# A change to a kernel

A Trainium2 kernel in raw Bass. Each change is traced through the code before it is run; then its result is given, and at the end why.

## The inputs

The reference program's inputs, by name, type and shape:

~~~text
x: float32 [128, 64, 1024]
itok_B_3_7: int32 [128]
itok_B_4_50: int32 [128]
L0_cond_A: float32 [8, 1024, 16]
L0_cond_B: float32 [8, 16, 1024]
L0_attn_bv_q: float32 [4, 256]
L0_attn_bv_k: float32 [4, 256]
L0_attn_bv_v: float32 [4, 256]
L0_cond2_A: float32 [64, 1024, 16]
L0_cond2_B: float32 [64, 16, 1024]
L0_ffn_W_res: float32 [16, 1024]
L0_ffn_W_pre: float32 [4, 1024]
L0_ffn_W_post: float32 [4, 1024]
L0_ffn_H_res_base: float32 [4, 4]
L0_ffn_H_pre_base: float32 [4]
L0_ffn_H_post_base: float32 [4]
L0_ffn_gate: float32 [1]
L0_ffn_W_branch: float32 [256, 256]
~~~

## The kernel

This version passes the check below. Parts that the changes do not touch are left out, as marked.

~~~python
from contextlib import ExitStack
import concourse.bass as bass
from concourse import mybir
ALU = mybir.AluOpType
ACT = mybir.ActivationFunctionType
AX = mybir.AxisListType.X
F32 = mybir.dt.float32
I32 = mybir.dt.int32
U32 = mybir.dt.uint32
P = 128
B, T, D = 128, 64, 1024
H, HD, R = 4, 256, 16
NA1, NA2 = 8, 64
NPAIR = B // 2
NGRP = NPAIR // 4
NBODY = NGRP // 2
NCH = D // P
NLG = 24 + R
TAU = 0.1
EPS = 1.1920929e-07
SCALE = 4.0 * float(HD) ** -0.5
CP = 16
NCHAIN = 2
NBATCH = NPAIR // (CP * NCHAIN)
HALF = 50
PER_BODY = 24
BPB = NBODY // NBATCH
C_ID, C_SEL, C_MQ, C_MR, C_M8, C_M4, C_CAU, C_EYE = 0, 128, 192, 194, 196, 204, 208, 272
NCON = 288
def program(nc, io):
    with ExitStack() as ctx:
        def sb(name, shape, dt=F32):
            return ctx.enter_context(nc.sbuf_tensor(name, shape, dt))
        def sem(name, n=None):
            if n is None:
                return ctx.enter_context(nc.semaphore(name))
            return [ctx.enter_context(nc.semaphore(f"{name}{i}")) for i in range(n)]
        tab_m = nc.dram_tensor("tab_m", [NA1 * R, H * R], F32).ap()
        tab_c = nc.dram_tensor("tab_c", [NA1 * R * NA2, H * R], F32).ap()
        tab_lg = nc.dram_tensor("tab_lg", [NA2 * R, NLG], F32).ap()
        tab_av = nc.dram_tensor("tab_av", [NA1 * R, D], F32).ap()
        tab_t2 = nc.dram_tensor("tab_t2", [NA2, P, HD], F32).ap()
# ... lines 43 to 64 left out
        brow = sb("brow", [P, 2, 2, D])
        bt = sb("bt", [P, 2, 2, NCH, P])
        cbuf = sb("cbuf", [P, 8192])
        a2_tab = cbuf[:, :]
        ut = cbuf[:, 0:4096].rearrange("p (u j c) -> p u j c", u=2, j=4)
        t2 = cbuf[:, 4096:8192].rearrange("p (u k c) -> p u k c", u=2, k=8)
        av = sb("av", [P, 2, D])
        soft = sb("soft", [P, 2, 4, H * T])
        prob = sb("prob", [P, 2, 4, H * T])
        c_stage = soft[:, :, :, :].rearrange("p u j c -> p (u j c)")
        obd = sb("obd", [P, 2, H * P])
        ubuf = sb("ubuf", [P, 2, H * P])
        mbd = sb("mbd", [P, 2, H, P])
        cbd = sb("cbd", [P, 2, H, 4 * R])
        lbd = sb("lbd", [P, 2, 4 * NLG])
        bn1 = sb("bn1", [P, 2, P])
# ... lines 81 to 98 left out
        ps = ctx.enter_context(nc.psum_tensor("ps", [P, 8, 512], F32))
# ... lines 100 to 104 left out
        wbr = ubuf[:, 1, :]
        bvt = sb("bvt", [H, 3, HD])
        bst = sb("bst", [H, 3, HD])
        bal = sb("bal", [H, 4])
        vqc = sb("vqc", [P, 2, 2, H])
        mst = mbd[:, 0, :, :]
        c24 = mbd[0:24, :, :, :].rearrange("p u h c -> p (u h c)")
        ws = av[:, :, :].rearrange("p u (j c) -> p u j c", j=H)
        eps_c = sb("eps_c", [P, 1])
        idx_av = sb("idx_av", [P, 2], U32)
        mout = cbd[:, 0, 0, :]
        lgs = prob[:, 0, :, :].rearrange("p j c -> p (j c)")
        lgo = prob[:, 1, :, :].rearrange("p j c -> p (j c)")
        in_con = sem("in_con"); in_ids = sem("in_ids"); in_a1 = sem("in_a1"); in_b2 = sem("in_b2")
        in_a2 = sem("in_a2"); in_w = sem("in_w"); in_bv = sem("in_bv"); in_h = sem("in_h")
        bind = sem("bind"); bind_t = sem("bind_t"); bind_c = sem("bind_c")
        a1_scaled = sem("a1_scaled"); vrow = sem("vrow"); avt_made = sem("avt_made")
        tm_mm = sem("tm_mm"); tm_mask = sem("tm_mask"); tm_made = sem("tm_made")
        tc_mm = sem("tc_mm"); tc_ev = sem("tc_ev"); tc_out = sem("tc_out")
        tl_mm = sem("tl_mm"); tl_ev = sem("tl_ev"); tl_t = sem("tl_t"); tl_ev2 = sem("tl_ev2")
        tw_mm = sem("tw_mm"); tw_ev = sem("tw_ev")
        tw_out = sem("tw_out", 2)
        tab_out = sem("tab_out"); tg_out = sem("tg_out"); gate_ok = sem("gate_ok")
        gexp = sem("gexp"); link_ok = sem("link_ok"); ix_ok = sem("ix_ok", 2)
        idx_ok = sem("idx_ok"); nx_ok = sem("nx_ok", 2); t2_copy = sem("t2_copy"); zeros_ok = sem("zeros_ok")
        x_in = sem("x_in", 4); b_in = sem("b_in", 2); rows_in = sem("rows_in", 2)
        wt_mm = sem("wt_mm", 2); wt_ok = sem("wt_ok", 2); cp_ok = sem("cp_ok", 2)
        xb_mm = sem("xb_mm", 2); bn_ok = sem("bn_ok", 2);
# ... lines 133 to 146 left out
        f_mm = sem("f_mm", 4); f_ok = sem("f_ok", 4); out_ok = sem("out_ok", 4)
        def bc(ap, axis, shape):
            return ap.unsqueeze(axis).broadcast_to(shape)
        block = ctx.enter_context(nc.Block())
        @block.sync
        def _(sp):
            sp.dma_start(ids[:, :], io["ids2"].unsqueeze(0)).then_inc(in_ids, 16)
            sp.dma_start(bvt[:, :, :], io["bv"].rearrange("k h c -> h k c")).then_inc(in_bv, 16)
            sp.dma_start(con[:, :], io["con"]).then_inc(in_con, 16)
            sp.dma_start(rowno[:, :], io["rowno"]).then_inc(in_con, 16)
            sp.dma_start(id1r[:, :], io["id1r"]).then_inc(in_con, 16)
            sp.dma_start(id2r[:, :], io["id2r"]).then_inc(in_con, 16)
            sp.dma_start(a1c, io["a1c"]).then_inc(in_a1, 16)
            sp.dma_start(a1t, io["a1t"]).then_inc(in_a1, 16)
            sp.dma_start(b2_tab.rearrange("p (i c) -> p i c", i=NA2),
                         io["b2g"].rearrange("i p c -> p i c")).then_inc(in_b2, 16)
            sp.dma_start(wct, io["wct"]).then_inc(in_w, 16)
            sp.dma_start(wbr.rearrange("p (k c) -> p k c", k=2),
                         io["w_branch"].rearrange("(k p) c -> p k c", p=P)).then_inc(in_w, 16)
            sp.dma_start(a2_tab, io["a2c"]).then_inc(in_a2, 16)
            for k, w in enumerate(("h_res", "h_pre", "h_post")):
                n0, n1 = (0, 16, 20, 24)[k:k + 2]
                sp.dma_start(base24[:, n0:n1], bass.AP(io[w].tensor, 0, [[0, P], [1, n1 - n0]])
                             ).then_inc(in_h, 16)
            sp.dma_start(gate[:, 0:1], bass.AP(io["gate"].tensor, 0, [[0, P], [1, 1]])
                         ).then_inc(in_h, 16)
            sp.dma_start(tab_t2[:, 0:H * R, :], io["a2t"]).then_inc(t2_copy, 16)
            sp.wait_ge(avt_made, 2)
            sp.dma_start(tab_av, a1t).then_inc(tab_out, 16)
            sp.wait_ge(tm_made, 1)
            sp.dma_start(tab_m, mout).then_inc(tab_out, 16)
            for k in range(2):
                sp.wait_ge(tc_ev, 8 * (k + 1))
                sp.dma_start(tab_c.rearrange("(p i) c -> p i c", p=P)[:, 32 * k:32 * k + 32, :],
                             c_stage.rearrange("p (i c) -> p i c", c=H * R)).then_inc(tc_out, 16)
                sp.wait_ge(tc_out, 16 * (k + 1))
            sp.wait_ge(tl_ev2, 8)
            sp.dma_start(tab_lg.rearrange("(k p) c -> p k c", p=P)[:, :, 0:24],
                         lgo[:, 0:8 * 24].rearrange("p (k c) -> p k c", c=24)).then_inc(tg_out, 16)
            sp.wait_ge(tl_ev, 3)
            gram = tab_lg.rearrange("(i k s r) c -> k s r i c", k=4, s=2, r=R)
            for k in range(4):
                for s in range(2):
                    p0 = (2 * k + s) * R
                    sp.dma_start(gram[k, s, :, :, 24:NLG],
                                 lgs[p0:p0 + R, 0:256].rearrange("p (i s c) -> p s i c", s=2, c=R)
                                 [:, s]).then_inc(tg_out, 16)
            sp.wait_ge(tc_mm, 16)
            def load_a(body, first=False):
                for u in range(2):
                    if not first:
                        sp.wait_ge(xb_mm[u], 2 * body)
                    for k in range(2):
                        sp.dma_start(xt[:, u, 2 * k:2 * k + 2, :],
                                     io["x"][bass.ds(((body * 2 + u) * 2 + k) * 2, 2)]
                                     .rearrange("n p c -> p n c")).then_inc(x_in[2 * u + k], 16)
            load_a(0, first=True)
# ... lines 204 to 206 left out
            def adapters(u, body):
                return [sp.value_load(ids[0:1, bass.ds((body * 2 + u) * 8 + q, 1)], min_val=0,
                                      max_val=NA2 - 1) for q in range(8)]
            def load_t2(u, i2):
                for q in range(8):
                    sp.dma_start(t2[:, u, q, :],
                                 tab_t2[bass.ds(i2[q], 1)].rearrange("i k c -> (i k) c")
                                 ).then_inc(t2_in[u], 16)
            def load_x(u, body, first=False):
                for k in range(2):
                    if not first:
                        sp.wait_ge(out_ok[2 * u + k], 16 * body)
                    sp.dma_start(xt[:, u, 2 * k:2 * k + 2, :],
                                 io["xrow"][bass.ds(((body * 2 + u) * 2 + k) * 2, 2)]
                                 .rearrange("n p c -> p n c")).then_inc(x_in[2 * u + k], 16)
            def store_c(u, body):
                for k in range(2):
                    for j in (2 * k, 2 * k + 1):
                        sp.wait_ge(f_ok[j], 4 * body + 2 * u + 2)
                    sp.dma_start(io["out"][bass.ds(((body * 2 + u) * 2 + k) * 2, 2)]
                                 .rearrange("n p c -> p n c"),
                                 xt[:, u, 2 * k:2 * k + 2, :]).then_inc(out_ok[2 * u + k], 16)
            for u in range(2):
                sp.wait_ge(xb_mm[u], 2 * NBODY)
                sp.wait_ge(tw_out[u], 16 * 16)
            sp.wait_ge(t2_copy, 16)
            sp.wait_ge(tw_mm, 32)
            for u in range(2):
                load_t2(u, adapters(u, 0))
                load_x(u, 0, first=True)
            with sp.Fori(0, NBODY - 1) as body:
# ... lines 238 to 247 left out
        def _(pe):
            pe.wait_ge(in_con, 64)
            pe.wait_ge(bind, 1)
            for w in range(2):
                for k in range(2):
                    mm = pe.transpose(ps[:, 0, (2 * w + k) * H:(2 * w + k + 1) * H],
                                      bst[:, w, k * P:(k + 1) * P], ident[0:H, 0:H])
            mm.then_inc(bind_t, 1)
            for h in range(H):
                mm = pe.matmul(ps[:, 1 + h // 2, (h % 2) * HD:(h % 2 + 1) * HD],
                               ident[0:H, h:h + 1].broadcast_to([H, P]), bst[:, 1, :],
                               start=True, stop=True)
            mm.then_inc(vrow, 1)
            pe.wait_ge(a1_scaled, 2)
            for h in range(H):
                for k in range(2):
                    c = (2 * h + k) * P
                    mm = pe.matmul(ps[:, 3, h * P:(h + 1) * P], a1qk[:, c:c + P], a1c[:, c:c + P],
                                   start=(k == 0), stop=(k == 1))
            mm.then_inc(tm_mm, 1)
            pe.wait_ge(in_b2, 16)
            b2v = b2_tab.rearrange("p (i k r) -> p i k r", i=NA2, k=NCH)
            n = 0
            for half in range(2):
                for h in range(H):
                    for s in range(2):
                        if n >= 4:
                            pe.wait_ge(tc_ev, n - 3)
                        for k in range(2):
                            c = 2 * h + k
                            mm = pe.matmul(ps[:, 4 + n % 4, 0:HD], a1v[:, c * P:(c + 1) * P],
                                           b2v[:, 32 * half + 16 * s:32 * half + 16 * s + 16, c, :],
                                           start=(k == 0), stop=(k == 1))
                        mm.then_inc(tc_mm, 1)
                        n += 1
            pe.wait_ge(in_w, 32)
# ... lines 284 to 286 left out
            for s in range(2):
                for c in range(NCH):
                    mm = pe.matmul(ps[0:24, s, :], wct[:, c * 24:(c + 1) * 24],
                                   a2_tab[:, c * D + s * 512:c * D + (s + 1) * 512],
                                   start=(c == 0), stop=(c == NCH - 1))
                mm.then_inc(tl_mm, 1)
            for i in range(8):
                for c in range(NCH):
                    for k in range(4):
                        a = a2_tab[:, c * D + (4 * i + k) * 2 * R:c * D + (4 * i + k + 1) * 2 * R]
                        mm = pe.matmul(ps[32 * k:32 * k + 32, 2, i * 2 * R:(i + 1) * 2 * R], a, a,
                                       start=(c == 0), stop=(c == NCH - 1))
            mm.then_inc(tl_mm, 1)
            pe.wait_ge(tl_ev, 2)
            for k in range(8):
                mm = pe.matmul(ps[:, 0, k * 24:(k + 1) * 24],
                               c24[:, k * P:(k + 1) * P], ident[0:24, 0:24],
                               start=True, stop=True)
            mm.then_inc(tl_t, 1)
            pe.wait_ge(tc_ev, 16)
            for g in range(8):
                for j in range(H):
# ... lines 309 to 311 left out
                    for k in range(2):
                        c = 2 * j + k
                        mm = pe.matmul(ps[:, 4 + j, 0:HD],
                                       a2_tab[:, c * D + g * P:c * D + (g + 1) * P],
                                       wbr[:, k * HD:(k + 1) * HD], start=(k == 0), stop=(k == 1))
                    mm.then_inc(tw_mm, 1)
            def turn_b(u, body, first=False):
                pe.wait_ge(b_in[u], 32 * (body + 1))
                for w in range(2):
                    for k in range(2):
                        if not (first and u == 0 and w == 0):
                            pe.wait_ge(wt_ok[k], 4 * body + 2 * u + w)
                        for c in range(4):
                            mm = pe.transpose(ps[:, k, c * P:(c + 1) * P],
                                              brow[:, u, w, (4 * k + c) * P:(4 * k + c + 1) * P],
                                              ident)
                        mm.then_inc(wt_mm[k], 1)
            def xb(u, w, body, first=False):
                if w == 0:
# ... lines 331 to 336 left out
                for c in range(NCH):
                    for j in range(4):
                        mm = pe.matmul(ps[32 * j:32 * j + 32, 2 + u, w * P:(w + 1) * P],
                                       bt[:, u, w, c, 32 * j:32 * j + 32],
                                       xt[:, u, j, c * P:(c + 1) * P],
                                       start=(c == 0), stop=(c == NCH - 1))
                mm.then_inc(xb_mm[u], 1)
            def turn(u, body):
                pe.wait_ge(bn_ok[u], 2 * body + 2)
                pe.transpose(ps[:, 2 + u, 256:384], btc[:, u, 0:P], ident)
            def query(u, body):
                pe.wait_ge(cp_ok[u], body + 1)
                pe.wait_ge(bd_ok[u], 3 * body + 1)
                for h in range(H):
                    mm = pe.matmul(ps[:, 2 + u, h * T:(h + 1) * T], mbd[:, u, h, :],
                                   btc[:, u, P:P + T], start=True, stop=True)
                mm.then_inc(q_mm[u], 1)
            def score(u, body, first=False):
                pe.wait_ge(q_ok[u], body + 1)
                if not (first and u == 0):
                    pe.wait_ge(s_min[1 - u], 2 * body + 2 * u)
                for j in range(4):
                    pe.matmul(ps[:, 4 + j, 0:H * T], btc[32 * j:32 * j + 32, u, 0:P],
                              qt[32 * j:32 * j + 32, u, :], start=True,
                              stop=True).then_inc(s_mm[u], 1)
            def attend(u, body):
                pe.wait_ge(p_ok[u], 2 * body + 2)
                pe.wait_ge(bt_ok[u], body + 1)
                for j in range(4):
                    pe.matmul(ps[32 * j:32 * j + 32, 2 + u, 0:H * T],
                              bn1[:, u, 32 * j:32 * j + 32], prob[:, u, j, :], start=True,
                              stop=True).then_inc(o_mm[u], 1)
            def cross(u, body):
                pe.wait_ge(obd_ok[u], body + 1)
                pe.wait_ge(oc_ok[u], body + 1)
                pe.wait_ge(bd_ok[u], 3 * body + 2)
                for h in range(H):
                    pe.matmul(ps[:, 2 + u, 256:320], obd[:, u, h * P:(h + 1) * P],
                              cbd[:, u, h, :], start=(h == 0), stop=False)
                pe.matmul(ps[:, 2 + u, 256:320], xb2[:, u, :], select, start=False,
                          stop=True).then_inc(c_mm[u], 1)
            def turn2(u, body):
                pe.wait_ge(b2_ok[u], body + 1)
                pe.wait_ge(u2_ok[u], body + 1)
                pe.transpose(ps[:, 2 + u, 320:448], bn2[:, u, :], ident).then_inc(b2t_mm[u], 1)
            def logit(u, body):
                pe.wait_ge(b2t_ok[u], body + 1)
                pe.wait_ge(bd_ok[u], 3 * body + 3)
                pe.matmul(ps[:, 2 + u, 0:4 * NLG], b2t[:, u, :], lbd[:, u, :], start=True,
                          stop=True).then_inc(lg_mm[u], 1)
            def slot(f, b, first=False):
                if f:
                    turn_b(*f, first)
                    xb(f[0], 0, f[1], first)
                if b:
                    attend(*b)
                if f:
                    xb(f[0], 1, f[1])
                if b:
                    cross(*b)
                if f:
                    turn(*f)
                    query(*f)
                if b:
                    turn2(*b)
                if f:
                    score(*f, first)
                if b:
                    logit(*b)
            def body_a(body, first=False, last=False):
                slot((1, body), (0, body), first)
                slot(None if last else (0, body + 1), (1, body))
# ... lines 409 to 416 left out
            def turn_u(u, k, body, first=False):
                for j in (2 * k, 2 * k + 1):
                    n = 4 * u + j
                    pe.wait_ge(u_ok[j % 2], 4 * body + n // 2 + 1)
                    if not (first and n < 2):
                        pe.wait_ge(ut_ok[j % 2], 4 * body + n // 2)
                    for h in range(H):
                        mm = pe.transpose(ps[:, j % 2, h * P:(h + 1) * P],
                                          ubuf[:, j % 2, h * P:(h + 1) * P], ident)
                    mm.then_inc(ut_mm[j % 2], 1)
            def final(u, half, body, first=False):
                if half == 0:
                    pe.wait_ge(t2_in[u], 128 * (body + 1))
                    pe.wait_ge(av_in[u], 16 * (body + 1))
                    pe.wait_ge(ob_ok[u], body + 1)
                for j in range(4):
                    if half == 0 and j < 2:
                        pe.wait_ge(ut_ok[0], 4 * body + 2 * u + j + 1)
                        pe.wait_ge(ut_ok[1], 4 * body + 2 * u + j + 1)
                    if not (first and u == 0 and half == 0):
                        pe.wait_ge(f_ok[j], 4 * body + 2 * u + half)
                    for h in range(2):
                        n = 2 * half + h
                        for q in range(2):
                            pe.matmul(ps[64 * q:64 * q + 64, 4 + j, h * HD:(h + 1) * HD],
                                      ut[:, u, j, n * P + 64 * q:n * P + 64 * q + 64],
                                      t2[:, u, 2 * j + q, :], start=(h == 0), stop=False,
                                      skip_group_check=True)
                for h in range(2):
                    n = 2 * half + h
                    for j in range(4):
                        rows = slice(32 * j, 32 * j + 32)
                        mm = pe.matmul(ps[:, 4 + j, h * HD:(h + 1) * HD],
                                       obd[rows, u, n * P:(n + 1) * P],
                                       av[rows, u, n * HD:(n + 1) * HD], start=False,
                                       stop=True, skip_group_check=True)
                        if h == 1:
                            mm.then_inc(f_mm[j], 1)
            def body_c(body, first=False, last=False):
                final(0, 0, body, first)
                turn_u(1, 0, body)
                final(0, 1, body)
                turn_u(1, 1, body)
                final(1, 0, body)
                if not last:
                    turn_u(0, 0, body + 1)
                final(1, 1, body)
                if not last:
                    turn_u(0, 1, body + 1)
            for u in range(2):
# ... lines 467 to 476 left out
        @block.scalar
        def _(act):
            act.preload_act_table_set("natural_log_exp_and_others")
            for n in range(16):
                act.wait_ge(tc_mm, n + 1)
                half, h, s = n // 8, (n // 2) % 4, n % 2
                if n == 8:
                    act.wait_ge(tc_out, 16)
                dst = c_stage.rearrange("p (i h r) -> p i h r", h=H, r=R)[:, 16 * s:16 * s + 16, h, :]
                act.activation(dst, ps[:, 4 + n % 4, 0:HD].rearrange("p (i r) -> p i r", r=R),
                               ACT.Copy).then_inc(tc_ev, 1)
            act.wait_ge(in_h, 64)
            act.activation(gate[:, 1:2], gate[:, 0:1], ACT.Abs).then_inc(gexp, 1)
            act.wait_ge(gexp, 1)
            act.activation(gate[:, 2:3], gate[:, 1:2], ACT.Exp, scale=-1.0).then_inc(gexp, 1)
            for s in range(2):
                act.wait_ge(tl_mm, s + 1)
                act.activation(c24[:, s * 512:(s + 1) * 512], ps[0:24, s, :], ACT.Copy
                               ).then_inc(tl_ev, 1)
            act.wait_ge(tl_mm, 3)
            act.activation(lgs[:, 0:256], ps[:, 2, 0:256], ACT.Copy).then_inc(tl_ev, 1)
            act.wait_ge(tl_t, 1)
            for k in range(8):
                act.activation(lgo[:, k * 24:(k + 1) * 24], ps[:, 0, k * 24:(k + 1) * 24],
                               ACT.Copy).then_inc(tl_ev2, 1)
            aw = tab_t2.rearrange("i (w j r) c -> w i j r c", w=2, j=H)[1]
            for g in range(8):
                if g >= 2:
                    act.wait_ge(tw_out[g % 2], 16 * 4 * (g // 2))
                for j in range(H):
                    act.wait_ge(tw_mm, 4 * g + j + 1)
                    act.activation(ws[:, g % 2, j, :], ps[:, 4 + j, 0:HD], ACT.Copy
                                   ).then_inc(tw_ev, 1)
                for j in range(H):
                    act.wait_ge(tw_ev, 4 * g + j + 1)
                    act.dma_start(aw[8 * g:8 * g + 8, j], ws[:, g % 2, j, :]
                                  ).then_inc(tw_out[g % 2], 16)
            def copy_b(u, w, body, first=False):
                act.wait_ge(wt_mm[0], 4 * body + 2 * u + w + 1)
                if not first:
                    act.wait_ge(xb_mm[u], 2 * body)
                act.activation(bt[:, u, w, 0:4, :], ps[:, 0, :].rearrange(
                    "p (k c) -> p k c", k=4), ACT.Copy).then_inc(wt_ok[0], 1)
            def turned(u, body, first=False):
                act.wait_ge(q_mm[u], body + 1)
                if not first:
                    act.wait_ge(o_mm[u], 4 * body)
                act.activation(bn1[:, u, :], ps[:, 2 + u, 256:384], ACT.Copy).then_inc(bt_ok[u], 1)
            def query(u, body):
                act.wait_ge(q_mm[u], body + 1)
                act.activation(qt[:, u, :], ps[:, 2 + u, 0:256], ACT.Copy).then_inc(q_ok[u], 1)
            def sigmoid(u, k, body):
                act.wait_ge(s_mm[u], 4 * body + 2 * k + 2)
                w = soft[:, u, 2 * k:2 * k + 2, :]
                e = 2 * body + k + 1
                act.activation(w, ps[:, 4 + 2 * k:6 + 2 * k, 0:H * T], ACT.Abs).then_inc(s_abs[u], 1)
                act.wait_ge(s_abs[u], e)
                act.activation(w, w, ACT.Exp, scale=-1.0).then_inc(s_e[u], 1)
                act.wait_ge(s_e[u], e)
                act.activation(w, w, ACT.Ln, bias=1.0).then_inc(s_ln[u], 1)
            def weight(u, k, body):
                e = 2 * body + k + 1
                act.wait_ge(s_min[u], e)
                w = prob[:, u, 2 * k:2 * k + 2, :]
                act.activation(w, w, ACT.Exp).then_inc(s_exp[u], 1)
            def keep_o(u, body):
                act.wait_ge(o_mm[u], 4 * body + 4)
                act.wait_ge(obd_ok[u], body + 1)
                act.activation(o_all[:, bass.ds(2 * body + u, 1), :],
                               ps[:, 2 + u, 0:H * T].unsqueeze(1), ACT.Copy).then_inc(oc_ok[u], 1)
            def turned2(u, body):
                act.wait_ge(b2t_mm[u], body + 1)
                act.activation(b2t[:, u, :], ps[:, 2 + u, 320:448], ACT.Copy).then_inc(b2t_ok[u], 1)
            def sums(c):
                return st[:, c, :].rearrange("p (t j k) -> p t j k", j=4, k=4)[:, :, :, 3]
            def k_ratio(c, n, batch):
                act.wait_ge(k_dif[c], batch * 99 + n + 1)
                act.activation(rho[:, c, :].rearrange("p (t i j) -> p t i j", i=4, j=4)[:, :, :, 1:4],
                               dif[:, c, 0:3 * CP].rearrange("p (t j) -> p t j", j=3)
                               .unsqueeze(2).broadcast_to([P, CP, 4, 3]), ACT.Exp
                               ).then_inc(k_rho[c], 1)
            def k_steps(m0, m1, nb, batch):
                for m in range(m0, m1):
                    for c in range(NCHAIN):
                        act.wait_ge(k_sum[c], batch * 99 + nb + m + 1)
                        act.activation((lcol if m % 2 == 0 else lrow)[:, c, :]
                                       .rearrange("p (t j) -> p t j", j=4), sums(c), ACT.Ln
                                       ).then_inc(k_ln[c], 1)
                    for c in range(NCHAIN):
                        k_ratio(c, nb + m, batch)
            def k_matrix(c, done):
                z = zz[:, c, :].rearrange("p (t i j) -> p t j i", i=4, j=4)
                act.activation(kc[:, c, :].rearrange("p (t j i) -> p t j i", i=4, j=4), z, ACT.Exp)
                act.activation(kr[:, c, :], zz[:, c, :], ACT.Exp).then_inc(done[c], 1)
# ... lines 571 to 605 left out
            def slot(f, b, first=False, k=lambda m0, m1: None):
                if b:
                    sigmoid(b[0], 0, b[1])
                k(0, 1)
                if f:
                    copy_b(f[0], 0, f[1], first)
                k(1, 2)
                if b:
                    sigmoid(b[0], 1, b[1])
                k(2, 3)
                if f:
                    copy_b(f[0], 1, f[1], first)
                k(3, 4)
                if b:
                    weight(b[0], 0, b[1])
                k(4, 5)
                if b:
                    weight(b[0], 1, b[1])
                k(5, 8)
                if b:
                    keep_o(*b)
                k(8, 10)
                if f:
                    query(*f)
                    turned(*f, first)
                k(10, 11)
                if b:
                    turned2(*b)
                k(11, 12)
            def body_a(body, nb=None, batch=0, first=False, last=False):
                def k(n):
                    if nb is None:
                        return lambda m0, m1: None
                    return lambda m0, m1: k_steps(n + m0, n + m1, nb, batch)
                slot((1, body), (0, body), first, k(0))
                slot(None if last else (0, body + 1), (1, body), False, k(12))
            def turned_u(u, j, body, first=False):
                b, n = j % 2, 4 * u + j
                act.wait_ge(ut_mm[b], 4 * body + n // 2 + 1)
                if not first:
                    act.wait_ge(f_mm[j], 4 * body + 2 * u - 2)
                act.activation(ut[:, u, j, :], ps[:, b, :], ACT.Copy).then_inc(ut_ok[b], 1)
            def body_c(body, nb=None, batch=0, first=False, last=False):
                for n in range(8):
                    if n < 4:
                        turned_u(1, n, body, first)
                    elif not last:
                        turned_u(0, n - 4, body + 1)
                    if nb is not None:
                        k_steps(3 * n, 3 * n + 3, nb, batch)
            slot((0, 0), None, first=True)
            body_a(0, first=True)
            with act.Fori(1, BPB) as i:
                body_a(i)
            k_start(0)
            with act.Fori(0, 2) as i:
                body_a(BPB + i, 1 + i * PER_BODY, 0)
# ... lines 663 to 679 left out
        def _(dve):
# ... lines 681 to 684 left out
            def link(ins):
                n_link[0] += 1
                ins.then_inc(link_ok, 1)
                dve.wait_ge(link_ok, n_link[0])
# ... lines 689 to 724 left out
            dve.tensor_reduce(mout.rearrange("p (h r) -> p h r", h=H),
                              mst.rearrange("p h (i r) -> p h r i", r=R), AX, ALU.add
                              ).then_inc(tm_made, 1)
            idx_m, idx_c, idx_l = (idx[:, :, k] for k in range(3))
            link(dve.scalar_tensor_tensor(out=idx_m, in0=id1r[:, :], scalar=float(R),
# ... lines 730 to 751 left out
            def copy_b(u, w, body, first=False):
                dve.wait_ge(wt_mm[1], 4 * body + 2 * u + w + 1)
                if not first:
                    dve.wait_ge(xb_mm[u], 2 * body)
                dve.tensor_copy(bt[:, u, w, 4:8, :], ps[:, 1, :].rearrange(
                    "p (k c) -> p k c", k=4)).then_inc(wt_ok[1], 1)
            def split(u, body, first=False):
                for w, dst in enumerate((btc, xb2)):
                    dve.wait_ge(xb_mm[u], 2 * body + 2)
                    if not first:
                        dve.wait_ge(c_mm[u], body)
                    dve.tensor_tensor(dst[:, u, 0:P].rearrange("p (q t) -> p q t", q=2),
                                      ps[:, 2 + u, w * P:(w + 1) * P]
                                      .rearrange("p (q t) -> p q t", q=2), mr, ALU.mult
                                      ).then_inc(bn_ok[u], 1)
                dve.wait_ge(bn_ok[u], 2 * body + 1)
                dve.tensor_tensor(btc[:, u, P:P + T], btc[:, u, 0:T], btc[:, u, T:P], ALU.add
                                  ).then_inc(cp_ok[u], 1)
            def minus(u, k, body):
                dve.wait_ge(s_ln[u], 2 * body + k + 1)
                dve.scalar_tensor_tensor(out=prob[:, u, 2 * k:2 * k + 2, :],
                                         in0=ps[:, 4 + 2 * k:6 + 2 * k, 0:H * T], scalar=0.0,
                                         in1=soft[:, u, 2 * k:2 * k + 2, :], op0=ALU.min,
                                         op1=ALU.subtract).then_inc(s_min[u], 1)
            def diag_o(u, body):
                dve.wait_ge(o_mm[u], 4 * body + 4)
                dve.tensor_tensor(obd[:, u, :].rearrange("p (h q t) -> p h q t", h=H, q=2),
                                  bc(ps[:, 2 + u, 0:256].rearrange("p (h t) -> p h t", h=H), 2,
                                     [P, H, 2, T]),
                                  con[:, C_MR:C_MR + 2].unsqueeze(1).unsqueeze(3)
                                  .broadcast_to([P, H, 2, T]), ALU.mult).then_inc(obd_ok[u], 1)
            def u2(u, body):
                dve.wait_ge(c_mm[u], body + 1)
                v = ps[:, 2 + u, 256:320].rearrange("p (j r) -> p j r", r=R)
                dve.tensor_tensor(bn2[:, u, :].rearrange("p (j q r) -> p j q r", q=2, r=R),
                                  bc(v, 2, [P, 4, 2, R]), mq, ALU.mult).then_inc(b2_ok[u], 1)
                dve.tensor_copy(u2_all[:, bass.ds((2 * body + u) * 4, 4), :], v
                                ).then_inc(u2_ok[u], 1)
# ... lines 790 to 802 left out
            def k_diff(c, n, batch, row):
                dve.wait_ge(k_ln[c], batch * 99 + n + 1)
                src = (lrow if row else lcol)[:, c, :].rearrange("p (t j) -> p t j", j=4)
                dve.tensor_tensor(dif[:, c, 0:3 * CP].rearrange("p (t j) -> p t j", j=3),
                                  src[:, :, 1:4], src[:, :, 0:3], ALU.subtract
                                  ).then_inc(k_dif[c], 1)
            def k_scan(c, n, batch, row):
                dve.wait_ge(k_rho[c], batch * 99 + n)
                dve.tensor_tensor_scan(st[:, c, :], rho[:, c, :], (kr if row else kc)[:, c, :],
                                       0.0, ALU.mult, ALU.add).then_inc(k_sum[c], 1)
            def k_steps(m0, m1, nb, batch):
                for m in range(m0, m1):
                    for c in range(NCHAIN):
                        k_scan(c, nb + m, batch, m % 2 == 1)
                    for c in range(NCHAIN):
                        k_diff(c, nb + m, batch, m % 2 == 1)
# ... lines 819 to 925 left out
            def slot(f, b, first=False, k=lambda m0, m1: None):
                k(0, 1)
                if f:
                    copy_b(f[0], 0, f[1], first)
                k(1, 2)
                if b:
                    minus(b[0], 0, b[1])
                k(2, 3)
                if f:
                    copy_b(f[0], 1, f[1], first)
                k(3, 4)
                if b:
                    minus(b[0], 1, b[1])
                k(4, 7)
                if b:
                    diag_o(*b)
                k(7, 9)
                if f:
                    split(*f, first)
                k(9, 10)
                if b:
                    u2(*b)
                k(10, 12)
                if b:
                    logits(*b, first)
            def body_a(body, nb=None, batch=0, first=False, last=False):
                def k(n):
                    if nb is None:
                        return lambda m0, m1: None
                    return lambda m0, m1: k_steps(n + m0, n + m1, nb, batch)
                slot((1, body), (0, body), first, k(0))
                slot(None if last else (0, body + 1), (1, body), False, k(12))
            def add(u, half, j, body):
                dve.wait_ge(f_mm[j], 4 * body + 2 * u + half + 1)
                if half == 0:
                    dve.wait_ge(x_in[2 * u + j // 2], 16 * (NBODY + body + 1))
                v = xt[:, u, j, half * 512:(half + 1) * 512]
                dve.tensor_tensor(v, v, ps[:, 4 + j, :], ALU.add).then_inc(f_ok[j], 1)
            def body_c(body, nb=None, batch=0):
                for n in range(16):
                    add(n // 8, n // 4 % 2, n % 4, body)
                    if nb is not None:
                        k_steps(3 * n // 2, 3 * (n + 1) // 2, nb, batch)
            slot((0, 0), None, first=True)
            body_a(0, first=True)
            with dve.Fori(1, BPB) as i:
                body_a(i)
            k_start(0)
            with dve.Fori(0, 2) as i:
                body_a(BPB + i, 1 + i * PER_BODY, 0)
# ... lines 976 to 989 left out
        def _(pool):
            def fetch_b(u):
                for w, src in enumerate(("b1r", "b2r")):
                    pool.indirect_dma_start(
                        brow[:, u, w, :], None, io[src],
                        bass.IndirectOffsetOnAxis(idx_now[:, u, 2 * w:2 * w + 1], 0)
                        ).then_inc(b_in[u], 16)
            def fetch_rows(u):
                for k, (dst, tab) in enumerate(((m_g, tab_m), (c_g, tab_c), (lg_g, tab_lg))):
                    pool.indirect_dma_start(dst[:, u, :], None, tab,
                                            bass.IndirectOffsetOnAxis(idx_now[:, u, k:k + 1], 0)
                                            ).then_inc(rows_in[u], 16)
            pool.wait_ge(idx_ok, 2)
            for u in range(2):
                pool.tensor_copy(idx_now[:, u, :], idx[:, u, :]).then_inc(nx_ok[u], 1)
                pool.wait_ge(nx_ok[u], 1)
                fetch_b(u)
            pool.wait_ge(tab_out, 32)
            pool.wait_ge(tc_out, 32)
            pool.wait_ge(tg_out, 144)
            fetch_rows(0)
            fetch_rows(1)
            m8 = con[:, C_M8:C_M8 + 8]
            m4 = con[:, C_M4:C_M4 + 4]
            def spread_m(u, body, first=False):
                pool.wait_ge(rows_in[u], 48 * (body + 1))
                if not first:
                    pool.wait_ge(q_mm[u], body)
                pool.tensor_tensor(mbd[:, u, :, :].rearrange("p h (k r) -> p h k r", r=R),
                                   bc(m_g[:, u, :].rearrange("p (h r) -> p h r", r=R), 2,
                                      [P, H, 8, R]),
                                   m8.unsqueeze(1).unsqueeze(3).broadcast_to([P, H, 8, R]),
                                   ALU.mult).then_inc(bd_ok[u], 1)
# ... lines 1023 to 1035 left out
            def mask(u, k, body):
                pool.wait_ge(s_exp[u], 2 * body + k + 1)
                v = prob[:, u, 2 * k:2 * k + 2, :].rearrange("p j (h t) -> p (j h) t", h=H)
                pool.tensor_tensor(v, v, bc(con[:, C_CAU:C_CAU + T], 1, [P, 2 * H, T]), ALU.mult
                                   ).then_inc(p_ok[u], 1)
            def next_rows(u, body, first):
                pool.wait_ge(b_in[u], 32 * (body + 1))
                for k in range(2):
                    pool.wait_ge(wt_mm[k], 4 * body + 2 * u + 2)
                pool.tensor_copy(idx_now[:, u, :], idx[:, bass.ds(2 * body + 2 + u, 1), :]
                                 .rearrange("p g k -> p (g k)")).then_inc(nx_ok[u], 1)
                pool.wait_ge(nx_ok[u], body + 2)
                pool.wait_ge(bd_ok[u], 3 * (body + 1))
            def slot(f, b, first=False, fetch=True):
                if f:
                    spread_m(*f, first)
                    spread_cl(*f, first)
                    if fetch:
                        next_rows(*f, first)
                if b:
                    mask(b[0], 0, b[1])
                    mask(b[0], 1, b[1])
                if f and fetch:
                    fetch_b(f[0])
                    fetch_rows(f[0])
            def body_a(body, first=False, last=False, next_last=False):
                slot((1, body), (0, body), first, fetch=not last)
                slot(None if last else (0, body + 1), (1, body), fetch=not next_last)
# ... lines 1064 to 1069 left out
            def attn_rows(u, body, first=False):
                g = bass.ds(2 * body + u, 1)
                if not first:
                    pool.wait_ge(f_mm[3], 4 * body + 2 * u - 2)
                    pool.wait_ge(av_in[u], 16 * body)
                pool.tensor_copy(idx_av[:, u:u + 1], idx[:, g, 0]).then_inc(ix_ok[u], 1)
# ... lines 1076 to 1084 left out
            def spread_u2(u, j, body, first=False):
                b, n = j % 2, 4 * u + j
                pair = bass.ds((2 * body + u) * 4 + j, 1)
                if not (first and n < 2):
                    pool.wait_ge(ut_mm[b], 4 * body + n // 2)
                pool.tensor_tensor(ubuf[:, b, :].rearrange("p (k r) -> p k r", r=R),
                                   bc(d_all[:, pair, :].rearrange("p g k -> p (g k)"), 2,
                                      [P, 32, R]),
                                   u2_all[:, pair, :].broadcast_to([P, 32, R]), ALU.mult
                                   ).then_inc(u_ok[b], 1)
            def rows_and_u(u, body, first=False):
                for j in range(4):
                    spread_u2(u, j, body, first)
                attn_rows(u, body, first)
            def body_c(body, first=False, last=False):
                rows_and_u(1, body, first)
                if not last:
                    rows_and_u(0, body + 1)
            for u in range(2):
                pool.wait_ge(c_mm[u], NBODY)
                pool.wait_ge(oc_ok[u], NBODY)
                pool.wait_ge(u2_ok[u], NBODY)
                pool.wait_ge(tw_out[u], 16 * 16)
            for batch in range(NBATCH):
                for c in range(NCHAIN):
                    pool.wait_ge(d_ok[c], 2 * (batch + 1))
                b0, first = batch * BPB, batch == 0
                rows_and_u(0, b0, first)
                body_c(b0, first)
# ... lines 1114 to 1131 left out
def kernel(**inputs):
# ... lines 1133 to 1139 left out
    i1, i2 = v["itok_B_3_7"], v["itok_B_4_50"]
    def rows(i):
        return np.repeat(i.reshape(NGRP, 8).T, R, axis=0)
    def by_channel(w):
        return w.reshape(w.shape[0], R, NCH, P).transpose(0, 3, 2, 1)
# ... lines 1145 to 1162 left out
    io = {k: nc.dram_tensor(f"in_{k}", a.shape, mybir.dt.from_np(a.dtype), kind="ExternalInput").ap()
          for k, a in arrays.items()}
    io["out"] = nc.dram_tensor("out", (NPAIR, P, D), F32, kind="ExternalOutput").ap()
# ... lines 1166 to 1169 left out
~~~

## The check

Each version is built for the chip and then run in the instruction-level simulator with its race detector on. The run must end, and the outputs must be finite and agree with the reference within bounds. A version can fail by a data race, a semaphore race, a deadlock, NaN or inf, wrong values, a read of memory that it has not written, or a refusal by the build. The simulator fills memory that was never written with NaN and refuses most reads of bytes that still belong to an earlier tile.

## Change 1, to the kernel above

~~~diff
--- before.py
+++ after.py
@@ -71,7 +71,7 @@
         av = sb("av", [P, 2, D])
         soft = sb("soft", [P, 2, 4, H * T])
         prob = sb("prob", [P, 2, 4, H * T])
-        c_stage = soft[:, :, :, :].rearrange("p u j c -> p (u j c)")
+        c_stage = bt[:, :, :, :, :].rearrange("p u w k c -> p (u w k c)")
         obd = sb("obd", [P, 2, H * P])
         ubuf = sb("ubuf", [P, 2, H * P])
         mbd = sb("mbd", [P, 2, H, P])
@@ -109,7 +109,9 @@
         vqc = sb("vqc", [P, 2, 2, H])
         mst = mbd[:, 0, :, :]
         c24 = mbd[0:24, :, :, :].rearrange("p u h c -> p (u h c)")
-        ws = av[:, :, :].rearrange("p u (j c) -> p u j c", j=H)
+        ws = [av[:, u, :].rearrange("p (j c) -> p j c", j=H) for u in range(2)]
+        ws += [soft[:, u, :, :].rearrange("p j c -> p (j c)").rearrange("p (j c) -> p j c", j=H)
+               for u in range(2)]
         eps_c = sb("eps_c", [P, 1])
         idx_av = sb("idx_av", [P, 2], U32)
         mout = cbd[:, 0, 0, :]
@@ -170,16 +172,12 @@
                              ).then_inc(in_h, 16)
             sp.dma_start(gate[:, 0:1], bass.AP(io["gate"].tensor, 0, [[0, P], [1, 1]])
                          ).then_inc(in_h, 16)
-            sp.dma_start(tab_t2[:, 0:H * R, :], io["a2t"]).then_inc(t2_copy, 16)
             sp.wait_ge(avt_made, 2)
             sp.dma_start(tab_av, a1t).then_inc(tab_out, 16)
             sp.wait_ge(tm_made, 1)
             sp.dma_start(tab_m, mout).then_inc(tab_out, 16)
-            for k in range(2):
-                sp.wait_ge(tc_ev, 8 * (k + 1))
-                sp.dma_start(tab_c.rearrange("(p i) c -> p i c", p=P)[:, 32 * k:32 * k + 32, :],
-                             c_stage.rearrange("p (i c) -> p i c", c=H * R)).then_inc(tc_out, 16)
-                sp.wait_ge(tc_out, 16 * (k + 1))
+            sp.wait_ge(tc_ev, 16)
+            sp.dma_start(tab_c.rearrange("(p i) c -> p (i c)", p=P), c_stage).then_inc(tc_out, 16)
             sp.wait_ge(tl_ev2, 8)
             sp.dma_start(tab_lg.rearrange("(k p) c -> p k c", p=P)[:, :, 0:24],
                          lgo[:, 0:8 * 24].rearrange("p (k c) -> p k c", c=24)).then_inc(tg_out, 16)
@@ -191,6 +189,7 @@
                     sp.dma_start(gram[k, s, :, :, 24:NLG],
                                  lgs[p0:p0 + R, 0:256].rearrange("p (i s c) -> p s i c", s=2, c=R)
                                  [:, s]).then_inc(tg_out, 16)
+            sp.dma_start(tab_t2[:, 0:H * R, :], io["a2t"]).then_inc(t2_copy, 16)
             sp.wait_ge(tc_mm, 16)
             def load_a(body, first=False):
                 for u in range(2):
@@ -429,29 +428,30 @@
                     pe.wait_ge(t2_in[u], 128 * (body + 1))
                     pe.wait_ge(av_in[u], 16 * (body + 1))
                     pe.wait_ge(ob_ok[u], body + 1)
-                for j in range(4):
-                    if half == 0 and j < 2:
-                        pe.wait_ge(ut_ok[0], 4 * body + 2 * u + j + 1)
-                        pe.wait_ge(ut_ok[1], 4 * body + 2 * u + j + 1)
-                    if not (first and u == 0 and half == 0):
-                        pe.wait_ge(f_ok[j], 4 * body + 2 * u + half)
+                for k in range(2):
+                    if half == 0:
+                        pe.wait_ge(ut_ok[0], 4 * body + 2 * u + k + 1)
+                        pe.wait_ge(ut_ok[1], 4 * body + 2 * u + k + 1)
+                    for j in (2 * k, 2 * k + 1):
+                        if not (first and u == 0 and half == 0):
+                            pe.wait_ge(f_ok[j], 4 * body + 2 * u + half)
+                        for h in range(2):
+                            n = 2 * half + h
+                            for q in range(2):
+                                pe.matmul(ps[64 * q:64 * q + 64, 4 + j, h * HD:(h + 1) * HD],
+                                          ut[:, u, j, n * P + 64 * q:n * P + 64 * q + 64],
+                                          t2[:, u, 2 * j + q, :], start=(h == 0), stop=False,
+                                          skip_group_check=True)
                     for h in range(2):
                         n = 2 * half + h
-                        for q in range(2):
-                            pe.matmul(ps[64 * q:64 * q + 64, 4 + j, h * HD:(h + 1) * HD],
-                                      ut[:, u, j, n * P + 64 * q:n * P + 64 * q + 64],
-                                      t2[:, u, 2 * j + q, :], start=(h == 0), stop=False,
-                                      skip_group_check=True)
-                for h in range(2):
-                    n = 2 * half + h
-                    for j in range(4):
-                        rows = slice(32 * j, 32 * j + 32)
-                        mm = pe.matmul(ps[:, 4 + j, h * HD:(h + 1) * HD],
-                                       obd[rows, u, n * P:(n + 1) * P],
-                                       av[rows, u, n * HD:(n + 1) * HD], start=False,
-                                       stop=True, skip_group_check=True)
-                        if h == 1:
-                            mm.then_inc(f_mm[j], 1)
+                        for j in (2 * k, 2 * k + 1):
+                            rows = slice(32 * j, 32 * j + 32)
+                            mm = pe.matmul(ps[:, 4 + j, h * HD:(h + 1) * HD],
+                                           obd[rows, u, n * P:(n + 1) * P],
+                                           av[rows, u, n * HD:(n + 1) * HD], start=False,
+                                           stop=True, skip_group_check=True)
+                            if h == 1:
+                                mm.then_inc(f_mm[j], 1)
             def body_c(body, first=False, last=False):
                 final(0, 0, body, first)
                 turn_u(1, 0, body)
@@ -480,15 +480,15 @@
             for n in range(16):
                 act.wait_ge(tc_mm, n + 1)
                 half, h, s = n // 8, (n // 2) % 4, n % 2
-                if n == 8:
-                    act.wait_ge(tc_out, 16)
-                dst = c_stage.rearrange("p (i h r) -> p i h r", h=H, r=R)[:, 16 * s:16 * s + 16, h, :]
+                i0 = 32 * half + 16 * s
+                dst = c_stage.rearrange("p (i h r) -> p i h r", h=H, r=R)[:, i0:i0 + 16, h, :]
                 act.activation(dst, ps[:, 4 + n % 4, 0:HD].rearrange("p (i r) -> p i r", r=R),
                                ACT.Copy).then_inc(tc_ev, 1)
             act.wait_ge(in_h, 64)
             act.activation(gate[:, 1:2], gate[:, 0:1], ACT.Abs).then_inc(gexp, 1)
             act.wait_ge(gexp, 1)
             act.activation(gate[:, 2:3], gate[:, 1:2], ACT.Exp, scale=-1.0).then_inc(gexp, 1)
+            act.wait_ge(tm_made, 1)
             for s in range(2):
                 act.wait_ge(tl_mm, s + 1)
                 act.activation(c24[:, s * 512:(s + 1) * 512], ps[0:24, s, :], ACT.Copy
@@ -501,15 +501,15 @@
                                ACT.Copy).then_inc(tl_ev2, 1)
             aw = tab_t2.rearrange("i (w j r) c -> w i j r c", w=2, j=H)[1]
             for g in range(8):
-                if g >= 2:
-                    act.wait_ge(tw_out[g % 2], 16 * 4 * (g // 2))
+                if g >= 4:
+                    act.wait_ge(tw_out[g % 2], 16 * 4 * (g // 2 - 1))
                 for j in range(H):
                     act.wait_ge(tw_mm, 4 * g + j + 1)
-                    act.activation(ws[:, g % 2, j, :], ps[:, 4 + j, 0:HD], ACT.Copy
+                    act.activation(ws[g % 4][:, j, :], ps[:, 4 + j, 0:HD], ACT.Copy
                                    ).then_inc(tw_ev, 1)
                 for j in range(H):
                     act.wait_ge(tw_ev, 4 * g + j + 1)
-                    act.dma_start(aw[8 * g:8 * g + 8, j], ws[:, g % 2, j, :]
+                    act.dma_start(aw[8 * g:8 * g + 8, j], ws[g % 4][:, j, :]
                                   ).then_inc(tw_out[g % 2], 16)
             def copy_b(u, w, body, first=False):
                 act.wait_ge(wt_mm[0], 4 * body + 2 * u + w + 1)
@@ -653,6 +653,9 @@
                         turned_u(0, n - 4, body + 1)
                     if nb is not None:
                         k_steps(3 * n, 3 * n + 3, nb, batch)
+            act.wait_ge(tc_out, 16)
+            for k in range(2):
+                act.wait_ge(tw_out[k], 16 * 16)
             slot((0, 0), None, first=True)
             body_a(0, first=True)
             with act.Fori(1, BPB) as i:
@@ -966,6 +969,7 @@
                     add(n // 8, n // 4 % 2, n % 4, body)
                     if nb is not None:
                         k_steps(3 * n // 2, 3 * (n + 1) // 2, nb, batch)
+            dve.wait_ge(tc_out, 16)
             slot((0, 0), None, first=True)
             body_a(0, first=True)
             with dve.Fori(1, BPB) as i:
@@ -1005,7 +1009,7 @@
                 pool.wait_ge(nx_ok[u], 1)
                 fetch_b(u)
             pool.wait_ge(tab_out, 32)
-            pool.wait_ge(tc_out, 32)
+            pool.wait_ge(tc_out, 16)
             pool.wait_ge(tg_out, 144)
             fetch_rows(0)
             fetch_rows(1)
~~~

### Trace

1. The hunks in diff order.
   - `c_stage` moves from `soft` (2\*4\*256 = 2048 words per partition) to `bt` (2\*2\*8\*128 = 4096 words).
   - `ws` becomes a list of four [P, 4, 256] views: two halves of `av`, two halves of `soft`.
   - SP: the `tab_t2[:, 0:H * R, :]` copy moves below the Gram stores. The two `tab_c` stores become one, so `tc_out` ends at 16 instead of 32.
   - PE `final`: the `j` loops are regrouped in pairs `k`; it touches banks 4-7, `ut_ok`, `f_ok`, `f_mm`.
   - ACT: `dst` uses `i0`, the `tc_out` wait at n == 8 goes, and `act.wait_ge(tm_made, 1)` is added.
   - ACT: the `tw` loop rotates over `g % 4`, with its wait starting at g = 4 on `tw_out[g % 2]`.
   - ACT and DVE wait on `tc_out` 16 before `slot`; ACT also waits on both `tw_out`. Pool's `tc_out` wait drops to 16.

2. Shapes of the new stage. `tab_c` has 8\*16\*64 = 8192 rows of 64, so `"(p i) c -> p (i c)"` with p = 128 gives [128, 4096], equal to `c_stage`. For n = 0, `i0` = 0; for n = 7 (h = 3, s = 1), `i0` = 16; for n = 8, `i0` = 32; for n = 15, `i0` = 48, ending at 64. All 64 i and four h are written before `sp.wait_ge(tc_ev, 16)` lets the store go. No slot of the stage is reused, so the n == 8 wait has nothing left to protect inside `c_stage`.

3. Could `bt` be overwritten while the store still reads it? The writers are ACT `copy_b` (chunks 0:4) and DVE `copy_b` (chunks 4:8). Both engines now execute a `tc_out` wait of 16 before their first `slot`, and only one DMA increments `tc_out`, so 16 means it has all landed. PE reads `bt` only after `wt_ok`. Closed by the two added waits. Whether a left-out alias also lives in `bt` is not shown.

4. What else did the removed n == 8 wait carry? SP passed `avt_made` 2 and `tm_made` 1 before the first `tab_c` store, so ACT beyond n = 8 knew both. `c24` is `mbd[0:24]` and `mst` is `mbd[:, 0]`, read by the DVE reduce that increments `tm_made`. The new `act.wait_ge(tm_made, 1)` stands ahead of the `c24` writes. PE also inherited `avt_made` through `tc_ev` 9 and up, before it writes banks 1 and 2 again; the lines after `pe.wait_ge(in_w, 32)` are left out, so whether PE waits there itself cannot be read.

5. The `tw` loop by hand. Each g issues four DMAs, each raising `tw_out[g % 2]` by 16, so 64 per g.
   - g = 0 writes `ws[0]`, and its DMAs go to `tw_out[0]`: total on offer 64.
   - g = 1 writes `ws[1]`; `tw_out[1]` has 64 on offer.
   - g = 2 writes `ws[2]` with no wait, since `if g >= 4`; its DMAs bring `tw_out[0]` to 128 on offer.
   - g = 3 writes `ws[3]`; `tw_out[1]` has 128 on offer.
   - g = 4 waits `tw_out[0]` >= 16\*4\*(2 - 1) = 64 and then overwrites `ws[0]`.

6. Does 64 at g = 4 prove that g = 0's four DMAs are done? Eight DMAs may be in flight on `tw_out[0]`: four reading `ws[0]` and four reading `ws[2]`. Nothing between them makes ACT wait on a DMA: `act.wait_ge(tw_mm, ...)` and `act.wait_ge(tw_ev, ...)` concern only PE and ACT. PE's reuse of banks 4-7 concerns the evacuation, and its left-out lines 309-311 can naturally wait only on `tw_ev`; a `tw_out` wait there is not printed.

7. Would the shared ACT queue order them? The Trainium skill, on DMA queues and completion order, says that completion is not FIFO per issuing engine, and that a DMA's 16 engines each post their own increment. Its account of why the count is 16 says that two DMAs in flight on one semaphore can fill an earlier one's count. So three complete g = 0 DMAs plus one g = 2 DMA, or a blend of engine increments, make 64. The wait can be met by different increments, and the question stays open against the code.

8. Compared with the earlier version: at g = 2 it waited for 64 while only 64 had ever been issued on `tw_out[0]`; at g = 4 for 128 of 128. Every wait was on the full total. Now g = 5 waits for 64 of 128 on `tw_out[1]`, g = 6 for 128 of 192 on `tw_out[0]`, and g = 7 for 128 of 192 on `tw_out[1]`. All four are partial. Doubling the buffers without doubling the semaphores is what makes them so.

9. Consequence on bytes: `act.activation(ws[g % 4][:, j, :], ...)` at g = 4 writes `av[:, 0]` while a g = 0 DMA may still read it. That is a data race behind the same wait; the ambiguous wait is executed before the write.

10. The rest of `tw`. `act.wait_ge(tw_out[k], 16 * 16)` equals 4 g's of 64 = 256, the full total, so `sigmoid` writing `soft` is ordered. SP and Pool wait for the same 256 before `t2` and `av` reuse. `soft` has no other printed early user, since `c_stage` left it.

11. `final`. For u = 0, body 0, k = 0 waits `ut_ok[0]` and `ut_ok[1]` at 1, covering j = 0 and 1; k = 1 waits at 2, covering j = 2 and 3. Each bank 4 + j keeps h = 0 with `start`, h = 1 without, then the `obd` matmuls, in program order on PE. `f_mm[3]` is still last, so `attn_rows`' wait on it still covers all four. For u = 1, half 1, the `f_ok[j]` wait is 4\*body + 3, which `add` reaches after its third pass on that bank. Sound.

12. `t2_copy`. Its SP consumer waits 16 before `load_t2`; it writes rows 0:64 of each `tab_t2` block while `aw` writes 64:128, so they are disjoint. Pool's `tc_out` 16 matches the single increment, and no printed wait still asks for 32, so no hang follows.

13. Weighing. The fault at g = 4 does not depend on hidden values: a wait for 64 with 128 on offer from unordered DMAs. It is met in the preparation, before the main loop, and the wait precedes the `ws[0]` overwrite that would race. The possible `avt_made` gap on PE is unseen and carries little weight. The forecast is a semaphore race on `tw_out`, with a data race on `av` as the next most likely label.

Verdict before the run: it fails with a semaphore race (chance of passing: 13 in 100).

### Result

The version failed with a semaphore race.

~~~text
SemaphoreRace: Activation (I-3291) waits for semaphore $126 tw_out0 >= 64, which can be met by Activation (I-3235) (incremented it to 16), Activation (I-3237) (incremented it to 32), Activation (I-3239) (incremented it to 48), Activation (I-3241) (incremented it to 64) and also by Activation (I-3267) (incremented it to 80), Activation (I-3269) (incremented it to 96), Activation (I-3271) (incremented it to 112), Activation (I-3273) (incremented it to 128): on hardware the wait may pass after either.
~~~

## Trying a fix

Steps 5 to 8 found it. I-3291 is the g = 4 wait for 64 on `tw_out0`; I-3235 to I-3241 are g = 0's stores and I-3267 to I-3273 are g = 2's. The repair must make each wait count every increment then on offer.

~~~diff
--- before.py
+++ after.py
@@ -502,6 +502,6 @@
             aw = tab_t2.rearrange("i (w j r) c -> w i j r c", w=2, j=H)[1]
             for g in range(8):
-                if g >= 4:
-                    act.wait_ge(tw_out[g % 2], 16 * 4 * (g // 2 - 1))
+                if g in (4, 5):
+                    act.wait_ge(tw_out[g % 2], 16 * 4 * 2)
                 for j in range(H):
                     act.wait_ge(tw_mm, 4 * g + j + 1)
~~~

At g = 4 and g = 5 each semaphore has exactly 128 on offer, so the wait proves all four slots' stores done; g = 6 and g = 7 then need none. Later stores are issued after these waits, and the closing total stays 256. All four slots and the closing waits remain. The risk is a second fault hidden so far: PE's lost `avt_made` order before banks 1 and 2, or an unseen alias in `bt`. Chance of passing: 80 in 100.

The patched version passed the check.

The run confirms the cause and the wait for 128; nothing ran on a chip. The patch cures the fault but adds more order than needed: g = 4 now waits for group 2's stores, and g = 5 for group 3's, giving up that overlap. "must make each wait count" is too strong: for the g = 4 wait, ordering group 2's stores after group 0's would also do. "Later stores are issued after these waits" fails for g = 4's, issued before the g = 5 wait; they raise `tw_out[0]`, which that wait does not read, so "exactly 128 on offer" holds only of the semaphore waited on. "PE's lost `avt_made` order" guessed at left-out lines.

## Why change 1 failed

The deciding rule is on the Trainium skill's DMA page: DMAs in flight on one semaphore can fill each other's count. Before the change, each reuse wait asked for all that had been issued on its semaphore. A run on a chip could go wrong: the page reports stale data measured on trn2 where two DMAs in flight shared one semaphore, and here `ws[0]` could be overwritten while a group 0 DMA still reads it (not run).

The trace in hindsight. Steps 5 to 7 decided it, and their count is the one that the message prints. Step 7 is loose on one point: by the DMA page, for a DMA issued from ACT only the k ≤ 16 engines that it uses post an increment on landing, and the issuing sequencer writes the rest at once. Step 8's counts hold, though the run stopped at g = 4, before the later ones. Its closing sentence is too strong: the patched version keeps two semaphores for four buffers and passes, because the amount awaited was at fault. Step 6's remark on PE lines 309-311 was a guess; the message shows that nothing there ordered the groups. Step 3's "PE reads `bt` only after `wt_ok`" rests partly on left-out lines of `xb`. The patched version lacks step 9's race on `av`: the waits at g = 4 and g = 5 cover groups 0 to 3, so g = 6 and g = 7 need none. The doubt of step 4 about `avt_made` on PE is untouched by the repair, and the patched version passes, so the checker found no fault there; it says nothing of the chip.

To carry over. Where several DMAs raise one semaphore, as in a staging ring made deeper, count what can have been issued on it before each reuse wait: a wait for less than that total, with unordered DMAs in flight, does not show that the old slot is free.
